# A change to a kernel

A Trainium2 kernel in Tile for eight cores. Each change is traced through the code before it is run; then its result is given, and at the end why.

## The inputs

From the reference program:

~~~python
kernel_name = 'mk_seq_preln_d1_jaxref_r4_629980'
~~~

The reference program's inputs, by name, type and shape, before any split over the cores:

~~~text
L0_attn_hidden_states: bfloat16 [4, 1024, 512]
L0_attn_q_w: bfloat16 [512, 512]
L0_attn_q_b: bfloat16 [512]
L0_attn_k_w: bfloat16 [512, 512]
L0_attn_k_b: bfloat16 [512]
L0_attn_v_w: bfloat16 [512, 512]
L0_attn_v_b: bfloat16 [512]
L0_attn_o_w: bfloat16 [512, 512]
L0_attn_o_b: bfloat16 [512]
L0_ffn_gating_w: bfloat16 [512, 8]
L0_ffn_w1: bfloat16 [8, 512, 2048]
L0_ffn_b1: bfloat16 [8, 2048]
L0_ffn_w2: bfloat16 [8, 2048, 512]
L0_ffn_b2: bfloat16 [8, 512]
~~~

## The kernel

This version passes the check below. Parts that the changes do not touch are left out, as marked.

~~~python
import concourse.bass as bass
import concourse.tile as tile
from concourse import mybir
from concourse.libnrt import PhysicalAddress
from concourse.masks import make_identity
from concourse.replica_groups import logical_to_physical_core_id
BF = mybir.dt.bfloat16
F32 = mybir.dt.float32
I32 = mybir.dt.int32
U32 = mybir.dt.uint32
ALU = mybir.AluOpType
ACT = mybir.ActivationFunctionType
AX = mybir.AxisListType
P = 128
NC = 8
ALL = [list(range(8))]
CAP = 1280
NT = CAP // P
ROUNDS = [(0, 512), (512, 896), (896, 1152), (1152, 1280)]
LAST = ROUNDS[3][0]
# ... lines 21 to 32 left out
def kernel(tc, ins, outs):
# ... lines 34 to 37 left out
    with ExitStack() as ctx:
        sb = ctx.enter_context(tc.sbuf_pool(name="sb", bufs=1))
        wk = ctx.enter_context(tc.sbuf_pool(name="wk", bufs=2))
        gp = ctx.enter_context(tc.sbuf_pool(name="gp", bufs=NT))
        at_cm = tc.sbuf_pool(name="at", bufs=1)
        at = at_cm.__enter__()
        ps = ctx.enter_context(tc.psum_pool(name="ps", bufs=6))
        ps2 = ctx.enter_context(tc.psum_pool(name="ps2", bufs=2))
        pid_v = nc.vector.partition_id()
        ctx.enter_context(tc.manual_schedule(engines={ENG.PE, ENG.DVE, ENG.Activation}))
        fin_all = sb.tile([P, 4, 8, 512], BF, name="fin_all")
        x_sb = at.tile([P, 4, 512], BF, name="x_sb")
        nc.sync.dma_start(out=x_sb[:], in_=x_in[0].rearrange("(i p) d -> p i d", p=P))
        wnat = {}
        wn_all = at.tile([P, 4, 4, 512], BF, name="wn_all")
        for n in ("k", "v", "q", "o"):
# ... lines 54 to 62 stand in the diff
        nc.sync.dma_start(out=gw[:], in_=ins["L0_ffn_gating_w"][:, :].rearrange("(c p) e -> p c e", p=P))
        b1_bf = sb.tile([P, 16], BF, name="b1_bf")
        nc.sync.dma_start(out=b1_bf[:], in_=ins["L0_ffn_b1"][0].rearrange("(m p) -> p m", p=P))
        b2_bf = sb.tile([P, 512], BF, name="b2_bf")
        nc.sync.dma_start(out=b2_bf[:], in_=ins["L0_ffn_b2"][:, :].broadcast_to([P, 512]))
        w1 = sb.tile([P, 4, 2048], BF, name="w1")
        nc.sync.dma_start(out=w1[:], in_=ins["L0_ffn_w1"][0].rearrange("(c p) h -> p c h", p=P))
        w2 = sb.tile([P, 16, 512], BF, name="w2")
        nc.sync.dma_start(out=w2[:], in_=ins["L0_ffn_w2"][0].rearrange("(c p) d -> p c d", p=P))
        ones = sb.tile([P, P], BF, name="ones")
        nc.vector.memset(ones[:], 1.0)
        neghalf = sb.tile([P, 4], F32, name="neghalf")
        nc.vector.memset(neghalf[:], -0.5)
        ident = sb.tile([P, P], BF, name="ident")
        make_identity(nc, ident[:])
        warm = ps2.tile([P, P], F32, name="warm", tag="s")
        for _ in range(48):
            nc.tensor.matmul(warm[:], lhsT=ones[:], rhs=ones[:], start=True, stop=True)
        warm_a = wk.tile([P, 4], F32, name="warm_a")
        nc.scalar.activation(out=warm_a[:], in_=neghalf[:], func=ACT.Exp)
        vaug = at.tile([P, 4, 16, 33], BF, name="vaug")
# ... lines 84 to 87 left out
        def evac(out_ap, in_ap):
            ecnt[0] += 1
            if ecnt[0] % 2:
                nc.scalar.copy(out=out_ap, in_=in_ap)
            else:
                nc.vector.tensor_copy(out=out_ap, in_=in_ap)
        def ln_stats(srcs, name):
            n = len(srcs)
            mv = wk.tile([P, n, 2], F32, name=name + "_mv")
            for k, src in enumerate(srcs):
                st = wk.tile([P, 6], F32, name=name + "_st")
                nc.vector.bn_stats(out=st[:], in_=src)
                nc.vector.bn_aggr(out=mv[:, k, :], in_=st[:])
            ve = wk.tile([P, n], F32, name=name + "_ve")
            nc.vector.tensor_scalar(out=ve[:], in0=mv[:, :, 1], scalar1=1e-5, scalar2=None, op0=ALU.add)
            rs = wk.tile([P, n], F32, name=name + "_rs")
# ... lines 104 to 106 left out
        def w_transpose(n, engines):
            wT[n] = at.tile([P, 4, 512], BF, name="wT_" + n)
            for c in range(4):
                pt = ps.tile([P, 4, P], BF, name="pt", tag="mm")
                for o in range(4):
                    nc.tensor.transpose(pt[:, o, :], wnat[n][:, o, c * P:(c + 1) * P], ident[:])
                if engines[c] == "a":
                    nc.scalar.copy(out=wT[n][:, c, :], in_=pt[:].rearrange("p a b -> p (a b)"))
                else:
                    nc.vector.tensor_copy(out=wT[n][:, c, :], in_=pt[:].rearrange("p a b -> p (a b)"))
# ... lines 117 to 137 stand in the diff
        iota_i = sb.tile([P, P], I32, name="iota_i")
        nc.gpsimd.iota(iota_i[:], pattern=[[1, P]], base=0, channel_multiplier=0)
        iota8 = sb.tile([P, 4, 8], F32, name="iota8")
        nc.gpsimd.tensor_copy(out=iota8[:], in_=iota_i[:, 0:8].unsqueeze(1).broadcast_to([P, 4, 8]))
        qb = sb.tile([P, 4], F32, name="qb")
        nc.gpsimd.tensor_copy(out=qb[:], in_=qb_bf[:])
        b1 = sb.tile([P, 16], F32, name="b1")
        nc.gpsimd.tensor_copy(out=b1[:], in_=b1_bf[:])
        notfirst = sb.tile([P, 8, 32], F32, name="notfirst")
        nc.gpsimd.memset(notfirst[:], 1.0)
        nc.gpsimd.memset(notfirst[:, :, 0:1], 0.0)
        iota_s = sb.tile([32, CAP], F32, name="iota_s")
        nc.gpsimd.iota(iota_s[:], pattern=[[1, CAP]], base=0, channel_multiplier=0, allow_small_or_imprecise_dtypes=True)
        sval = sb.tile([P, NT], F32, name="sval")
        nc.gpsimd.iota(sval[:], pattern=[[P, NT]], base=0, channel_multiplier=1, allow_small_or_imprecise_dtypes=True)
# ... lines 153 to 158 stand in the diff
            e = wk.tile([P, 512], BF, name="elu_e")
            r = wk.tile([P, 512], BF, name="elu_r")
            if bias is None:
                nc.scalar.activation(out=e[:], in_=src, func=ACT.Exp)
                nc.vector.tensor_scalar(out=r[:], in0=src, scalar1=0.0, scalar2=None, op0=ALU.max)
            else:
                nc.scalar.activation(out=e[:], in_=src, func=ACT.Exp, bias=bias)
                nc.vector.tensor_scalar(out=r[:], in0=src, scalar1=bias, scalar2=0.0, op0=ALU.add, op1=ALU.max)
            nc.vector.scalar_tensor_tensor(out=dst, in0=e[:], scalar=1.0, in1=r[:], op0=ALU.min, op1=ALU.add)
        kp = at.tile([P, 4, 512], BF, name="kp", tag="kp")
        for i in range(4):
            pk = ps.tile([P, 512], F32, name="pk", tag="mm")
            for c in range(4):
                nc.tensor.matmul(pk[:], lhsT=xnT[:, c, i * P:(i + 1) * P], rhs=wT["k"][:, c, :],
# ... lines 173 to 184 stand in the diff
            pkv = ps2.tile([32, 8, 33], F32, name="pkv", tag="s")
            for h in range(8):
                hh = g * 8 + h
                for i in range(4):
                    nc.tensor.matmul(pkv[:, h, :], lhsT=kp[:, i, hh * 32:(hh + 1) * 32], rhs=vaug[:, i, hh, :],
                                     start=(i == 0), stop=(i == 3))
            nc.vector.tensor_copy(out=kv[:, g * 264:(g + 1) * 264], in_=pkv[:].rearrange("p a b -> p (a b)"))
        kv_all = at.tile([32, 8, 16 * 33], BF, name="kv_all")
        with tc.collective(replica_groups=ALL, shared_outs=[kv_all[:]], sems=1) as cc:
            inc = cc.remote_dma_broadcast_einops(kv_all[:], kv[:], remote_sem=cc.sems[0], repeat="R p f -> S p R f")
            cc.wait_inc(cc.sems[0], inc, acquire=[kv_all[:]])
        qpT = at.tile([P, 4, 512], BF, name="qpT")
        for m in range(4):
            pq = ps.tile([P, 512], F32, name="pq", tag="mm")
            for c in range(4):
                nc.tensor.matmul(pq[:], lhsT=wT["q"][:, c, m * P:(m + 1) * P], rhs=xnT[:, c, :],
# ... lines 201 to 225 stand in the diff
        nc.vector.tensor_tensor(out=kvs[:].rearrange("p a b c -> p (a b c)").unsqueeze(1),
                                in0=kv_pair[:, bass.ds(pair, 1), 0, :],
                                in1=kv_pair[:, bass.ds(pair, 1), 1, :], op=ALU.add)
        for r in range(4):
# ... lines 230 to 243 stand in the diff
            for g in range(2):
                pn = ps.tile([P, 2, 132], F32, name="pn", tag="mm")
                for m2 in range(2):
                    m = g * 2 + m2
                    nc.tensor.matmul(pn[:, m2, :], lhsT=qpT[:, m, i * P:(i + 1) * P], rhs=bd[:, m, :], start=True, stop=True)
                nc.vector.tensor_scalar(out=z[:, 2 * g:2 * g + 2, :], in0=pn[:, :, 128:132], scalar1=1e-6, scalar2=None, op0=ALU.add)
                pa.append(pn)
            rz = wk.tile([P, 4, 4], F32, name="rz")
            nc.vector.reciprocal(out=rz[:], in_=z[:])
            an = wk.tile([P, 4, 4, 32], BF, name="an")
            for g in range(2):
                nc.vector.tensor_tensor(out=an[:, 2 * g:2 * g + 2], in0=pa[g][:, :, 0:128].rearrange("p m (r e) -> p m r e", r=4),
                                        in1=rz[:, 2 * g:2 * g + 2, :].unsqueeze(3).broadcast_to([P, 2, 4, 32]), op=ALU.mult)
            an_t[i] = an
        def s2(i):
            pt = ps.tile([P, 4, P], BF, name="pt", tag="mm")
            for m in range(4):
                nc.tensor.transpose(pt[:, m, :], an_t[i][:, m].rearrange("p r e -> p (r e)"), ident[:])
# ... lines 262 to 286 stand in the diff
                pt = ps.tile([P, 4, P], BF, name="pt", tag="mm")
# ... lines 288 to 327 stand in the diff
                cc.remote_dma_broadcast_einops(xs[h].rearrange("r p t d -> r p (t d)"),
                                               xnb[:, 2 * h:2 * h + 2, :].rearrange("p i d -> p (i d)"),
                                               remote_sem=cc.sems[2 * h], repeat="R p f -> S R p f")
                if h == 0:
                    cc.remote_dma_broadcast_einops(cum_all[:], cumT[:], remote_sem=cc.sems[1], repeat="R p f -> S p R f")
            cc.wait_inc(cc.sems[0], 16, acquire=[xs[0]])
            cc.wait_inc(cc.sems[1], 16, acquire=[cum_all[:]])
            cc.wait_inc(cc.sems[2], 16, acquire=[xs[1]])
        ptab = ps2.tile([32, 132], F32, name="ptab", tag="s")
        for c in range(8):
            nc.tensor.matmul(ptab[:, 0:128], lhsT=W1s[:, c, :], rhs=cum_all[:, c, :], start=(c == 0), stop=(c == 7))
        for c in range(8):
            nc.tensor.matmul(ptab[:, 128:129], lhsT=W2s[:, c, :], rhs=cum_all[:, c, 127:128], start=(c == 0), stop=(c == 7))
        bT = sb.tile([32, 1], F32, name="bT")
        nc.vector.tensor_copy(out=bT[:], in_=ptab[:, 128:129])
        bTi = sb.tile([32, 2], I32, name="bTi")
        nc.vector.tensor_copy(out=bTi[:, 0:1], in_=ptab[:, 128:129])
        nc.scalar.copy(out=tab[:, 0:128], in_=ptab[:, 0:128])
        eT = sb.tile([32, 1], F32, name="eT")
        nc.vector.tensor_tensor(out=eT[:], in0=bT[:], in1=ptab[:, 127:128], op=ALU.add)
        nc.vector.tensor_scalar(out=bTi[:, 1:2], in0=bTi[:, 0:1], scalar1=127, scalar2=None, op0=ALU.bitwise_and)
        nc.vector.tensor_copy(out=tab[:, 131:132], in_=bTi[:, 1:2])
        nc.vector.tensor_tensor(out=tab[:, 130:131], in0=bT[:], in1=bTi[:, 1:2], op=ALU.subtract)
# ... lines 351 to 358 stand in the diff
                                           op0=ALU.is_lt, op1=ALU.mult)
# ... lines 360 to 377 stand in the diff
        xgs = []
        for T in range(NT):
            xg = ff.tile([P, 512], BF, name=f"xg{T}")
# ... lines 381 to 386 stand in the diff
        nc.scalar.activation(out=ex[:], in_=md[:], func=ACT.Exp)
        ssum = sb.tile([P, 4], F32, name="ssum")
        nc.vector.tensor_reduce(out=ssum[:], in_=ex[:], axis=AX.X, op=ALU.add)
        rsum = sb.tile([P, 4], F32, name="rsum")
        nc.vector.reciprocal(out=rsum[:], in_=ssum[:])
        g = sb.tile([P, 4, 2], F32, name="g")
        nc.vector.tensor_tensor(out=g[:], in0=ex[:, :, 0:2], in1=rsum[:].unsqueeze(2).broadcast_to([P, 4, 2]), op=ALU.mult)
        gs = sb.tile([P, 4], F32, name="gs")
        nc.vector.tensor_reduce(out=gs[:], in_=g[:], axis=AX.X, op=ALU.add)
        nc.vector.tensor_scalar(out=gs[:], in0=gs[:], scalar1=1e-8, scalar2=None, op0=ALU.add)
# ... lines 397 to 399 left out
        nc.vector.tensor_tensor(out=wgt[:], in0=g[:], in1=gr[:].unsqueeze(2).broadcast_to([P, 4, 2]), op=ALU.mult)
        dmask = sb.tile([32, 8, 8, 4], BF, name="dmask")
        nc.vector.tensor_tensor(
            out=dmask[:],
            in0=ident[0:32, 0:32].rearrange("k (i e) -> k e i", e=8).unsqueeze(2).broadcast_to([32, 8, 8, 4]),
            in1=cum_all[:, :, 127:128].rearrange("k c o -> k o c").unsqueeze(3).broadcast_to([32, 8, 8, 4]), op=ALU.mult)
        ptot = ps2.tile([P, 256], F32, name="ptot", tag="s")
        nc.tensor.matmul(ptot[:], lhsT=ones[0:32, :], rhs=dmask[:].rearrange("k e c i -> k (e c i)"), start=True, stop=True)
        cum = sb.tile([P, 8, 32], F32, name="cum")
        nc.vector.tensor_tensor_scan(out=cum[:].rearrange("p a b -> p (a b)"), data0=notfirst[:].rearrange("p a b -> p (a b)"),
                                     data1=ptot[:], initial=0.0, op0=ALU.mult, op1=ALU.add)
        base = sb.tile([P, 8, 32], F32, name="base")
        nc.vector.tensor_tensor(out=base[:].rearrange("p a b -> p (a b)"), in0=cum[:].rearrange("p a b -> p (a b)"),
                                in1=ptot[:], op=ALU.subtract)
        ppos = ps2.tile([P, 32], F32, name="ppos", tag="s")
        nc.tensor.matmul(ppos[:], lhsT=upper[:], rhs=sel[:], start=True, stop=True)
        slo = sb.tile([P, 4, 8], F32, name="slo")
        nc.vector.tensor_copy(out=slo[:], in_=base[:, :, bass.ds(pid_v * 4, 4)].rearrange("p e i -> p i e"))
        nc.vector.tensor_tensor(out=slo[:], in0=slo[:], in1=ppos[:].rearrange("p (i e) -> p i e", e=8), op=ALU.add)
# ... lines 419 to 425 stand in the diff
        nc.vector.tensor_tensor(out=wgt[:], in0=wgt[:], in1=valid[:], op=ALU.mult)
        def yrow(dst, src, cap, nm):
            sli = sb.tile([P, 8], I32, name=nm + "sli")
            nc.vector.tensor_scalar(out=sli[:].rearrange("p (a b) -> p a b", b=2), in0=src, scalar1=cap, scalar2=None, op0=ALU.min)
            q = [sb.tile([P, 8], I32, name=f"{nm}q{j}") for j in range(4)]
            nc.vector.tensor_scalar(out=q[0][:], in0=sli[:], scalar1=127, scalar2=None, op0=ALU.bitwise_and)
            nc.vector.tensor_scalar(out=q[1][:], in0=sli[:], scalar1=7, scalar2=None, op0=ALU.logical_shift_right)
            nc.vector.tensor_scalar(out=q[2][:], in0=sli[:], scalar1=63, scalar2=None, op0=ALU.bitwise_and)
            nc.vector.tensor_scalar(out=q[3][:], in0=q[0][:], scalar1=6, scalar2=None, op0=ALU.logical_shift_right)
            f = [sb.tile([P, 8], F32, name=f"{nm}f{j}") for j in range(3)]
            nc.vector.scalar_tensor_tensor(out=f[0][:], in0=q[0][:], scalar=float(NT - 1), in1=q[1][:], op0=ALU.mult, op1=ALU.add)
            nc.vector.scalar_tensor_tensor(out=f[1][:], in0=q[2][:], scalar=2.0, in1=q[3][:], op0=ALU.mult, op1=ALU.add)
            nc.vector.scalar_tensor_tensor(out=f[1][:], in0=f[1][:], scalar=float(LAST), in1=f[0][:], op0=ALU.add, op1=ALU.subtract)
            nc.vector.tensor_scalar(out=f[2][:], in0=sli[:], scalar1=float(LAST), scalar2=None, op0=ALU.is_ge)
            nc.vector.tensor_tensor(out=f[1][:], in0=f[1][:], in1=f[2][:], op=ALU.mult)
            nc.vector.tensor_tensor(out=f[0][:], in0=f[0][:], in1=f[1][:], op=ALU.add)
            nc.vector.scalar_tensor_tensor(out=dst, in0=mif[:], scalar=float(CAP),
                                           in1=f[0][:].rearrange("p (a b) -> p a b", b=2), op0=ALU.mult, op1=ALU.add)
        scap = sb.tile([P, 1], F32, name="scap")
        nc.vector.tensor_copy(out=scap[:], in_=smax[:, bass.ds(pid_v, 1)])
        yrow(pk[:, :, 256:258], slot[:], scap[:], "a")
        yrow(pk[:, :, 260:262], slot[:], float(CAP - 1), "b")
        late = sb.tile([P, 3, 8], F32, name="late")
        for g in range(3):
            nc.vector.tensor_scalar(out=late[:, g, :], in0=cum[:, :, 8 * g + 7], scalar1=float(ROUNDS[g][1]), scalar2=None,
                                    op0=ALU.is_gt)
        flag = sb.tile([P, 1], F32, name="flag")
        nc.vector.tensor_reduce(out=flag[:], in_=late[:].rearrange("p g e -> p (g e)"), axis=AX.X, op=ALU.add)
# ... lines 454 to 536 stand in the diff
                        pa = PhysicalAddress.from_phys(_peer(arm, 0), node_id=arm.node_id_4)
                        cc.remote_dma(fin_all[:, g, 2 * me:2 * me + 2, :], fin[:], remote_sem=cc.sems[5 + g],
# ... lines 539 to 549 stand in the diff
            cc.wait_inc(cc.sems[0], 16, acquire=[X1all[:, :, :, :]])
            ps_ = pid_s % 4
            for i in range(2):
                nc.sync.dma_start(
# ... lines 554 to 560 stand in the diff
                if t < 3:
                    tr(4 + t)
                ffn2(t)
# ... lines 564 to 588 stand in the diff
                gt = []
                for k in range(2):
                    gk = gp.tile([P, 512], BF, name=f"gk{t % 2}{k}", bufs=1)
                    nc.gpsimd.indirect_dma_start(out=gk[:], out_offset=None, in_=Yr,
                                                 in_offset=bass.IndirectOffsetOnAxis(ap=rf[:, k:k + 1], axis=0))
                    gt.append(gk)
# ... lines 595 to 601 stand in the diff
~~~

## The check

Each version is built for the chip and then run in the instruction-level simulator with its race detector on. The run must end, and the outputs must be finite and agree with the reference within bounds. A version can fail by a data race, a semaphore race, a deadlock, NaN or inf, wrong values, a read of memory that it has not written, or a refusal by the build. The simulator fills memory that was never written with NaN and refuses most reads of bytes that still belong to an earlier tile. Tile gives a tile its slot at its first write; tiles of one tag take their slots in the order in which the code first writes them, while other ready work may be reordered; a deadlock over slots is found when the kernel is built. The race detector takes semaphore waits and drains, with what follows from them, as order. Queue order serves between TensorE's matmuls and transposes, except in the row-tile case below; on another engine it does not order a compute instruction's write after an earlier compute instruction's read, whatever the distance. It also counts as data races, when nothing orders them, two engines on one PSUM bank and 32-partition quadrant, reads included; two matmuls from different row tiles of one tiling mode into one bank and quadrant; and two Pool instructions in which different Q7 cores both read or both write the same 16 partitions, the cores being counted from each operand's start partition. A wait on an engine's compute instruction covers its earlier compute instructions. Most reads of SBUF or PSUM bytes last written under another tensor's name are refused, padding included.

## Change 1, to the kernel above

~~~diff
--- before.py
+++ after.py
@@ -54,9 +54,11 @@
             wnat[n] = wn_all[:, len(wnat)]
             nc.scalar.dma_start(
                 out=wnat[n], in_=ins[f"L0_attn_{n}_w"][:, :].rearrange("(o p) d -> p o d", p=P))
-        brow = at.tile([1, 3, 512], BF, name="brow")
-        for j, n in enumerate(("k", "v", "o")):
+        brow = at.tile([1, 2, 512], BF, name="brow")
+        for j, n in enumerate(("k", "o")):
             nc.sync.dma_start(out=brow[0:1, j, :], in_=ins[f"L0_attn_{n}_b"][:].unsqueeze(0))
+        vb = at.tile([P, 512], BF, name="vb")
+        nc.sync.dma_start(out=vb[:], in_=ins["L0_attn_v_b"][:].unsqueeze(0).broadcast_to([P, 512]))
         qb_bf = sb.tile([P, 4], BF, name="qb_bf")
         nc.sync.dma_start(out=qb_bf[:], in_=ins["L0_attn_q_b"][:].rearrange("(m p) -> p m", p=P))
         gw = sb.tile([P, 4, 8], BF, name="gw")
@@ -117,21 +119,22 @@
         xnT = at.tile([P, 4, 512], BF, name="xnT")
         st1 = [ln_stats([x_sb[:, i0, :], x_sb[:, i0 + 1, :]], f"ln1{i0}") for i0 in (0, 2)]
         w_transpose("k", "aaaa")
+        xns = []
         for i in range(4):
             mv, rs = st1[i // 2]
             k = i % 2
-            xn = wk.tile([P, 512], BF, name="xn")
+            xn = at.tile([P, 512], BF, name=f"xn{i}")
             nc.vector.tensor_scalar(out=xn[:], in0=x_sb[:, i, :], scalar1=mv[:, k, 0:1], scalar2=rs[:, k:k + 1],
                                     op0=ALU.subtract, op1=ALU.mult)
+            xns.append(xn)
+        for i in range(4):
             pt = ps.tile([P, 4, P], BF, name="pt", tag="mm")
             for c in range(4):
-                nc.tensor.transpose(pt[:, c, :], xn[:, c * P:(c + 1) * P], ident[:])
+                nc.tensor.transpose(pt[:, c, :], xns[i][:, c * P:(c + 1) * P], ident[:])
             if i % 2:
                 nc.vector.tensor_copy(out=xnT[:, :, i * P:(i + 1) * P], in_=pt[:])
             else:
                 nc.scalar.copy(out=xnT[:, :, i * P:(i + 1) * P], in_=pt[:])
-            if i == 1:
-                w_transpose("v", "adad")
         upper = sb.tile([P, P], BF, name="upper")
         nc.gpsimd.affine_select(out=upper[:], in_=ones[:], pattern=[[1, P]], compare_op=ALU.is_gt,
                                 fill=0.0, base=0, channel_multiplier=-1)
@@ -153,6 +156,20 @@
         smax = sb.tile([P, 8], F32, name="smax")
         for g in range(4):
             nc.gpsimd.memset(smax[:, 2 * g:2 * g + 2], float(ROUNDS[g][1] - 1))
+        tab = sb.tile([32, 132], BF, name="tab")
+        ti = sb.tile([32, 2], I32, name="ti")
+        nc.gpsimd.iota(ti[:, 0:1], pattern=[[0, 1]], base=0, channel_multiplier=1)
+        nc.vector.tensor_scalar(out=ti[:, 1:2], in0=ti[:, 0:1], scalar1=3, scalar2=None, op0=ALU.bitwise_and)
+        nc.gpsimd.tensor_copy(out=tab[:, 129:130], in_=ti[:, 1:2])
+        nc.vector.tensor_tensor(out=ti[:, 0:1], in0=ti[:, 0:1], in1=ti[:, 1:2], op=ALU.subtract)
+        nc.gpsimd.tensor_scalar(out=tab[:, 128:129], in0=ti[:, 0:1], scalar1=128.0, scalar2=None, op0=ALU.mult)
+        W1s = sb.tile([32, 8, 32], BF, name="W1s")
+        nc.gpsimd.memset(W1s[:], 0.0)
+        own_e = sb.tile([32, 4], BF, name="own_e")
+        nc.vector.tensor_copy(out=own_e[:].unsqueeze(2),
+                              in_=ident[0:32, 0:32].rearrange("k (i e) -> k i e", e=8)[:, :, bass.ds(pid_v, 1)])
+        for c in range(8):
+            nc.gpsimd.tensor_copy(out=W1s[:, c, 4 * c:4 * c + 4], in_=own_e[:])
         for g in range(4):
             nc.gpsimd.memset(fin_all[:, g], 0.0)
         def elu1(dst, src, bias=None):
@@ -173,12 +190,19 @@
                                  start=(c == 0), stop=False)
             nc.tensor.matmul(pk[:], lhsT=ones[0:1, :], rhs=brow[0:1, 0, :], start=False, stop=True)
             elu1(kp[:, i, :], pk[:])
+            if i == 0:
+                w_transpose("v", "adad")
             pv = ps.tile([P, 512], F32, name="pv", tag="mm")
             for c in range(4):
                 nc.tensor.matmul(pv[:], lhsT=xnT[:, c, i * P:(i + 1) * P], rhs=wT["v"][:, c, :],
-                                 start=(c == 0), stop=False)
-            nc.tensor.matmul(pv[:], lhsT=ones[0:1, :], rhs=brow[0:1, 1, :], start=False, stop=True)
-            nc.scalar.copy(out=vaug[:, i, :, 0:32], in_=pv[:].rearrange("p (h e) -> p h e", h=16))
+                                 start=(c == 0), stop=(c == 3))
+            nc.vector.tensor_tensor(out=vaug[:, i, :, 0:32], in0=pv[:].rearrange("p (h e) -> p h e", h=16),
+                                    in1=vb[:].rearrange("p (h e) -> p h e", h=16), op=ALU.add)
+        W2s = sb.tile([32, 8, 32], BF, name="W2s")
+        nc.vector.tensor_tensor_scan(out=W2s[:].rearrange("p a b -> p (a b)"),
+                                     data0=notfirst[0:32].rearrange("p a b -> p (a b)"),
+                                     data1=W1s[:].rearrange("p a b -> p (a b)"), initial=0.0, op0=ALU.mult, op1=ALU.add)
+        nc.vector.tensor_tensor(out=W2s[:], in0=W2s[:], in1=W1s[:], op=ALU.subtract)
         w_transpose("q", "adad")
         kv = at.tile([32, 16 * 33], BF, name="kv")
         for g in range(2):
@@ -201,25 +225,6 @@
                                  start=(c == 0), stop=(c == 3))
             elu1(qpT[:, m, :], pq[:], bias=qb[:, m:m + 1])
         w_transpose("o", "aaaa")
-        tab = sb.tile([32, 132], BF, name="tab")
-        ti = sb.tile([32, 2], I32, name="ti")
-        nc.gpsimd.iota(ti[:, 0:1], pattern=[[0, 1]], base=0, channel_multiplier=1)
-        nc.vector.tensor_scalar(out=ti[:, 1:2], in0=ti[:, 0:1], scalar1=3, scalar2=None, op0=ALU.bitwise_and)
-        nc.gpsimd.tensor_copy(out=tab[:, 129:130], in_=ti[:, 1:2])
-        nc.vector.tensor_tensor(out=ti[:, 0:1], in0=ti[:, 0:1], in1=ti[:, 1:2], op=ALU.subtract)
-        nc.gpsimd.tensor_scalar(out=tab[:, 128:129], in0=ti[:, 0:1], scalar1=128.0, scalar2=None, op0=ALU.mult)
-        W1s = sb.tile([32, 8, 32], BF, name="W1s")
-        nc.gpsimd.memset(W1s[:], 0.0)
-        own_e = sb.tile([32, 4], BF, name="own_e")
-        nc.vector.tensor_copy(out=own_e[:].unsqueeze(2),
-                              in_=ident[0:32, 0:32].rearrange("k (i e) -> k i e", e=8)[:, :, bass.ds(pid_v, 1)])
-        for c in range(8):
-            nc.gpsimd.tensor_copy(out=W1s[:, c, 4 * c:4 * c + 4], in_=own_e[:])
-        W2s = sb.tile([32, 8, 32], BF, name="W2s")
-        nc.vector.tensor_tensor_scan(out=W2s[:].rearrange("p a b -> p (a b)"),
-                                     data0=notfirst[0:32].rearrange("p a b -> p (a b)"),
-                                     data1=W1s[:].rearrange("p a b -> p (a b)"), initial=0.0, op0=ALU.mult, op1=ALU.add)
-        nc.vector.tensor_tensor(out=W2s[:], in0=W2s[:], in1=W1s[:], op=ALU.subtract)
         kvs = at.tile([32, 4, 4, 33], F32, name="kvs")
         pair = pid_v // 2
         kv_pair = kv_all[:].rearrange("p (a b) f -> p a b f", b=2)
@@ -230,14 +235,13 @@
             nc.vector.tensor_copy(out=bd[32 * r:32 * r + 32, :, 32 * r:32 * r + 32], in_=kvs[:, :, r, 0:32])
             nc.scalar.copy(out=bd[32 * r:32 * r + 32, :, 128 + r:129 + r], in_=kvs[:, :, r, 32:33])
         aT = at.tile([P, 4, 512], BF, name="aT", tag="kp")
-        x1 = at.tile([P, 4, 512], F32, name="x1")
         xnb = at.tile([P, 4, 512], BF, name="xnb")
         pk = sb.tile([P, 4, 262], I32, name="pk")
         mv2 = sb.tile([P, 4, 2], F32, name="mv2")
         rs2 = sb.tile([P, 4], F32, name="rs2")
         ve2 = sb.tile([P, 4], F32, name="ve2")
         plg = ps2.tile([P, 4, 8], F32, name="plg", tag="s")
-        an_t, lo_t = {}, {}
+        an_t, lo_t, po_t, xf_t = {}, {}, {}, {}
         def s1(i):
             z = wk.tile([P, 4, 4], F32, name="z")
             pa = []
@@ -262,25 +266,36 @@
             nc.scalar.copy(out=aT[:, :, i * P:(i + 1) * P], in_=pt[:])
         def s3(i):
             po = ps.tile([P, 512], F32, name="po", tag="mm")
-            nc.tensor.matmul(po[:], lhsT=ones[0:1, :], rhs=brow[0:1, 2, :], start=True, stop=False)
+            nc.tensor.matmul(po[:], lhsT=ones[0:1, :], rhs=brow[0:1, 1, :], start=True, stop=False)
             for m in range(4):
                 nc.tensor.matmul(po[:], lhsT=aT[:, m, i * P:(i + 1) * P], rhs=wT["o"][:, m, :],
-                                 start=False, stop=(m == 3))
-            nc.vector.tensor_tensor(out=x1[:, i, :], in0=po[:], in1=x_sb[:, i, :], op=ALU.add)
+                                 start=False, stop=False)
+            nc.tensor.matmul(po[:], lhsT=ident[:], rhs=x_sb[:, i, :], start=False, stop=True)
             st = wk.tile([P, 6], F32, name="ln2_st")
-            nc.vector.bn_stats(out=st[:], in_=x1[:, i, :])
+            nc.vector.bn_stats(out=st[:], in_=po[:])
             nc.vector.bn_aggr(out=mv2[:, i, :], in_=st[:])
             nc.vector.tensor_scalar(out=ve2[:, i:i + 1], in0=mv2[:, i, 1:2], scalar1=1e-5, scalar2=None, op0=ALU.add)
             nc.gpsimd.tensor_tensor(out=rs2[:, i:i + 1], in0=ve2[:, i:i + 1], in1=neghalf[:, 0:1], op=ALU.pow)
+            po_t[i] = po
         def s5(i):
             xf = wk.tile([P, 512], F32, name="xf")
-            nc.vector.tensor_scalar(out=xf[:], in0=x1[:, i, :], scalar1=mv2[:, i, 0:1], scalar2=rs2[:, i:i + 1],
+            nc.vector.tensor_scalar(out=xf[:], in0=po_t[i][:], scalar1=mv2[:, i, 0:1], scalar2=rs2[:, i:i + 1],
                                     op0=ALU.subtract, op1=ALU.mult)
             nc.scalar.copy(out=xnb[:, i, :], in_=xf[:])
+            nc.scalar.copy(out=pk[:].bitcast(BF)[:, i, 0:512], in_=po_t[i][:])
+            xf_t[i] = xf
+        def s5b(i):
             lo = wk.tile([P, 512], BF, name="lo")
-            eng = nc.gpsimd if i < 2 else nc.vector
-            eng.tensor_tensor(out=lo[:], in0=xf[:], in1=xnb[:, i, :], op=ALU.subtract)
+            nc.vector.tensor_tensor(out=lo[:], in0=xf_t[i][:], in1=xnb[:, i, :], op=ALU.subtract)
             lo_t[i] = lo
+        lg = sb.tile([P, 4, 8], F32, name="lg")
+        mx = sb.tile([P, 4, 8], F32, name="mx")
+        mi = sb.tile([P, 4, 8], U32, name="mi")
+        def route(i):
+            if i >= 0:
+                nc.vector.tensor_copy(out=lg[:, i, :], in_=plg[:, i, :])
+                nc.vector.max(out=mx[:, i, :], in_=lg[:, i, :])
+                nc.vector.max_index(out=mi[:, i, :], in_max=mx[:, i, :], in_values=lg[:, i, :])
         def s6(i):
             hT_ = []
             for nm, src in (("hi", xnb[:, i, :]), ("lo", lo_t[i][:])):
@@ -288,40 +303,34 @@
                 for c in range(4):
                     nc.tensor.transpose(pt[:, c, :], src[:, c * P:(c + 1) * P], ident[:])
                 tt = wk.tile([P, 4, P], BF, name="gT_" + nm)
-                if nm == "hi" or i < 2:
+                if nm == "hi":
                     nc.scalar.copy(out=tt[:], in_=pt[:])
                 else:
                     nc.vector.tensor_copy(out=tt[:], in_=pt[:])
                 hT_.append(tt)
+            route(i - 1)
             k = 0
             for tt in hT_:
                 for c in range(4):
                     nc.tensor.matmul(plg[:, i, :], lhsT=tt[:, c, :], rhs=gw[:, c, :], start=(k == 0), stop=(k == 7))
                     k += 1
         Xall = nc.dram_tensor("Xall", [8, P, 4, 512], BF)
-        s1(0); s1(1); s2(0); s1(2); s2(1); s3(0); s1(3); s2(2); s3(1); s2(3); s3(2); s5(0); s5(1); s3(3)
-        s5(2); s5(3); s6(0); s6(1); s6(2); s6(3)
-        lg = sb.tile([P, 4, 8], F32, name="lg")
-        nc.vector.tensor_copy(out=lg[:], in_=plg[:])
-        mx = sb.tile([P, 4, 8], F32, name="mx")
-        mi = sb.tile([P, 4, 8], U32, name="mi")
-        for i in range(4):
-            nc.vector.max(out=mx[:, i, :], in_=lg[:, i, :])
-            nc.vector.max_index(out=mi[:, i, :], in_max=mx[:, i, :], in_values=lg[:, i, :])
+        s1(0); s1(1); s2(0); s1(2); s2(1); s3(0); s1(3); s2(2); s3(1); s5(0); s2(3); s3(2); s5b(0); s5(1); s3(3)
+        s5b(1); s5(2); s6(0); s5b(2); s5(3); s6(1); s5b(3); s6(2); s6(3)
+        route(3)
         mif = sb.tile([P, 4, 2], F32, name="mif")
         nc.vector.tensor_copy(out=mif[:], in_=mi[:, :, 0:2])
-        oh = [sb.tile([P, 4, 8], F32, name=f"oh{k}") for k in range(2)]
-        for k in range(2):
-            nc.vector.tensor_tensor(out=oh[k][:], in0=iota8[:], in1=mif[:, :, k:k + 1].broadcast_to([P, 4, 8]),
-                                    op=ALU.is_equal)
+        ohb = sb.tile([P, 2, 4, 8], F32, name="ohb")
+        nc.vector.tensor_tensor(out=ohb[:], in0=iota8[:].unsqueeze(1).broadcast_to([P, 2, 4, 8]),
+                                in1=mif[:].rearrange("p i k -> p k i").unsqueeze(3).broadcast_to([P, 2, 4, 8]), op=ALU.is_equal)
+        oh = [ohb[:, 0], ohb[:, 1]]
         sel = sb.tile([P, 32], BF, name="sel")
-        nc.vector.tensor_tensor(out=sel[:].rearrange("p (i e) -> p i e", i=4), in0=oh[0][:], in1=oh[1][:], op=ALU.add)
+        nc.vector.tensor_tensor(out=sel[:].rearrange("p (i e) -> p i e", i=4), in0=oh[0], in1=oh[1], op=ALU.add)
         pst = ps2.tile([32, P], BF, name="pst", tag="s")
         nc.tensor.transpose(pst[:], sel[:], ident[:])
         cumT = sb.tile([32, P], BF, name="cumT")
         nc.vector.tensor_tensor_scan(out=cumT[:], data0=ones[0:32, :], data1=pst[:], initial=0.0, op0=ALU.mult, op1=ALU.add)
         cum_all = sb.tile([32, 8, P], BF, name="cum_all")
-        nc.scalar.copy(out=pk[:].bitcast(BF)[:, :, 0:512], in_=x1[:])
         xs = [Xall[:, :, 2 * h:2 * h + 2, :] for h in range(2)]
         with tc.collective(replica_groups=ALL, shared_outs=[*xs, cum_all[:]], sems=3) as cc:
             for h in range(2):
@@ -351,8 +360,10 @@
         ohT = sb.tile([32, CAP], BF, name="ohT")
         geT = sb.tile([32, CAP], BF, name="geT")
         grow = sb.tile([P, NT], I32, name="grow")
-        for t0, t1 in ((0, 3), (3, 6), (6, 9), (9, 10)):
-            n = t1 - t0
+        IG = ((0, 3), (3, 6), (6, 9), (9, 10))
+        pxs = {}
+        def idx1(q):
+            t0, t1 = IG[q]
             cs = slice(t0 * P, t1 * P)
             nc.vector.tensor_scalar(out=geT[:, cs], in0=iota_s[:, cs], scalar1=bT[:], scalar2=None, op0=ALU.is_ge)
             nc.vector.scalar_tensor_tensor(out=ohT[:, cs], in0=iota_s[:, cs], scalar=eT[:], in1=geT[:, cs],
@@ -360,18 +371,24 @@
             px = ps.tile([P, 3, 132], F32, name="px", tag="mm")
             for t in range(t0, t1):
                 nc.tensor.matmul(px[:, t - t0, :], lhsT=ohT[:, t * P:(t + 1) * P], rhs=tab[:], start=True, stop=True)
+            pxs[q] = px
+        def idx2(q):
+            t0, t1 = IG[q]
+            n = t1 - t0
+            px = pxs[q]
             rr = wk.tile([P, 3], F32, name="rr")
             nc.vector.tensor_reduce(out=rr[:, 0:n], in_=px[:, 0:n, 130:132], axis=AX.X, op=ALU.add)
-            nc.vector.tensor_tensor(out=rr[:, 0:n], in0=sval[:, t0:t1], in1=rr[:, 0:n], op=ALU.subtract)
             f = wk.tile([P, 3], F32, name="fr")
             nc.vector.tensor_reduce(out=f[:, 0:n], in_=px[:, 0:n, 128:130], axis=AX.X, op=ALU.add)
+            nc.vector.tensor_tensor(out=rr[:, 0:n], in0=sval[:, t0:t1], in1=rr[:, 0:n], op=ALU.subtract)
             cn = wk.tile([P, 3], F32, name="cn")
-            junk = wk.tile([P, P], BF, name="junk")
             for j in range(n):
+                junk = wk.tile([P, P], BF, name="junk")
                 nc.vector.tensor_scalar(out=junk[:], in0=px[:, j, 0:128], scalar1=rr[:, j:j + 1], scalar2=0.0,
                                         op0=ALU.is_le, op1=ALU.add, accum_out=cn[:, j:j + 1])
             nc.vector.scalar_tensor_tensor(out=f[:, 0:n], in0=cn[:, 0:n], scalar=4.0, in1=f[:, 0:n], op0=ALU.mult, op1=ALU.add)
             nc.vector.tensor_scalar(out=grow[:, t0:t1], in0=f[:, 0:n], scalar1=4095.0, scalar2=None, op0=ALU.min)
+        idx1(0); idx1(1); idx2(0); idx1(2); idx2(1); idx1(3); idx2(2); idx2(3)
         at_cm.__exit__(None, None, None)
         ff = ctx.enter_context(tc.sbuf_pool(name="ff", bufs=1, reuse_waits="tile"))
         Xr = Xall[:, :, :, :].rearrange("r p t d -> (r p t) d")
@@ -381,6 +398,50 @@
             nc.gpsimd.indirect_dma_start(out=xg[:], out_offset=None, in_=Xr,
                                          in_offset=bass.IndirectOffsetOnAxis(ap=grow[:, T:T + 1], axis=0))
             xgs.append(xg)
+        xT = ff.tile([P, 4, CAP], BF, name="xT")
+        hT = ff.tile([P, 16, CAP], BF, name="hT")
+        y = ff.tile([P, NT, 512], BF, name="y")
+        X1all = nc.dram_tensor("X1all", [8, P, 4, 262], I32)
+        Y = nc.dram_tensor("Yall", [8, CAP, 512], BF)
+        Yr = Y[:, :, :].rearrange("r s d -> (r s) d")
+        YA = Y[:, 0:LAST, :].rearrange("r (p t) d -> r p t d", t=NT - 1)
+        YB = Y[:, LAST:CAP, :].rearrange("r (q h) d -> r q (h d)", h=2)
+        of = out[:, :, :].rearrange("b s d -> (b s) d").rearrange("(g j p) d -> p g j d", p=P, j=8)
+        pc = ff.tile([P, 4, 2, 260], I32, name="pc")
+        rowc = sb.tile([P, 4, 2, 2], I32, name="rowc")
+        wc = sb.tile([P, 4, 2, 2], F32, name="wc")
+        ylast = ff.tile([64, 2, 512], BF, name="ylast")
+        pid_s = nc.sync.partition_id()
+        def tr(T):
+            pt = ps.tile([P, 4, P], BF, name="pt", tag="mm")
+            for d in range(4):
+                nc.tensor.transpose(pt[:, d, :], xgs[T][:, d * P:(d + 1) * P], ident[:])
+            evac(xT[:, :, T * P:(T + 1) * P], pt[:])
+        def ffn1(n0, n1, only=""):
+            n = n1 - n0
+            for hc in range(16):
+                ph = ps.tile([P, 512], F32, name="ph", tag="mm")
+                for d in range(4):
+                    nc.tensor.matmul(ph[:, 0:n], lhsT=w1[:, d, hc * P:(hc + 1) * P], rhs=xT[:, d, n0:n1],
+                                     start=(d == 0), stop=(d == 3))
+                if hc % 2 or only == "a":
+                    nc.scalar.activation(out=hT[:, hc, n0:n1], in_=ph[:, 0:n], func=ACT.Relu, bias=b1[:, hc:hc + 1])
+                else:
+                    nc.vector.tensor_scalar(out=hT[:, hc, n0:n1], in0=ph[:, 0:n], scalar1=b1[:, hc:hc + 1], scalar2=0.0,
+                                            op0=ALU.add, op1=ALU.max)
+        def ffn2(t):
+            py = ps.tile([P, 512], F32, name="py", tag="mm")
+            if t == NT - 1:
+                nc.tensor.matmul(py[:], lhsT=ones[0:1, :], rhs=b2_bf[0:1, :], start=True, stop=False)
+            for hc in range(16):
+                nc.tensor.matmul(py[:], lhsT=hT[:, hc, t * P:(t + 1) * P], rhs=w2[:, hc, :],
+                                 start=(hc == 0 and t < NT - 1), stop=(hc == 15))
+            if t < NT - 1:
+                nc.vector.tensor_tensor(out=y[:, t, :], in0=py[:], in1=b2_bf[:], op=ALU.add)
+            else:
+                nc.vector.tensor_copy(out=ylast[:, 0, :], in_=py[0:64, :])
+                nc.scalar.copy(out=ylast[:, 1, :], in_=py[64:128, :])
+        tr(0); ffn1(0, P, "a"); tr(1); ffn1(P, 2 * P, "a")
         md = sb.tile([P, 4, 8], F32, name="md")
         nc.vector.tensor_tensor(out=md[:], in0=mx[:], in1=mx[:, :, 0:1].broadcast_to([P, 4, 8]), op=ALU.subtract)
         ex = sb.tile([P, 4, 8], F32, name="ex")
@@ -419,7 +480,7 @@
         slot = sb.tile([P, 4, 2], F32, name="slot")
         for k in range(2):
             tmp = sb.tile([P, 4, 8], F32, name=f"sltmp{k}")
-            nc.vector.tensor_tensor(out=tmp[:], in0=slo[:], in1=oh[k][:], op=ALU.mult)
+            nc.vector.tensor_tensor(out=tmp[:], in0=slo[:], in1=oh[k], op=ALU.mult)
             nc.vector.tensor_reduce(out=slot[:, :, k], in_=tmp[:], axis=AX.X, op=ALU.add)
         valid = sb.tile([P, 4, 2], F32, name="valid")
         nc.vector.tensor_scalar(out=valid[:], in0=slot[:], scalar1=float(CAP), scalar2=None, op0=ALU.is_lt)
@@ -454,83 +515,43 @@
         flag_i = sb.tile([P, 1], I32, name="flag_i")
         nc.vector.tensor_copy(out=flag_i[:], in_=flag[:])
         nc.vector.tensor_copy(out=pk[:].bitcast(F32)[:, :, 258:260], in_=wgt[:])
-        xT = ff.tile([P, 4, CAP], BF, name="xT")
-        hT = ff.tile([P, 16, CAP], BF, name="hT")
-        y = ff.tile([P, NT, 512], BF, name="y")
-        X1all = nc.dram_tensor("X1all", [8, P, 4, 262], I32)
-        Y = nc.dram_tensor("Yall", [8, CAP, 512], BF)
-        Yr = Y[:, :, :].rearrange("r s d -> (r s) d")
-        YA = Y[:, 0:LAST, :].rearrange("r (p t) d -> r p t d", t=NT - 1)
-        YB = Y[:, LAST:CAP, :].rearrange("r (q h) d -> r q (h d)", h=2)
-        of = out[:, :, :].rearrange("b s d -> (b s) d").rearrange("(g j p) d -> p g j d", p=P, j=8)
-        pc = ff.tile([P, 4, 2, 260], I32, name="pc")
-        rowc = sb.tile([P, 4, 2, 2], I32, name="rowc")
-        wc = sb.tile([P, 4, 2, 2], F32, name="wc")
-        ylast = ff.tile([64, 2, 512], BF, name="ylast")
-        pid_s = nc.sync.partition_id()
-        def tr(T):
-            pt = ps.tile([P, 4, P], BF, name="pt", tag="mm")
-            for d in range(4):
-                nc.tensor.transpose(pt[:, d, :], xgs[T][:, d * P:(d + 1) * P], ident[:])
-            evac(xT[:, :, T * P:(T + 1) * P], pt[:])
-        def ffn1(n0, n1):
-            n = n1 - n0
-            for hc in range(16):
-                ph = ps.tile([P, 512], F32, name="ph", tag="mm")
-                for d in range(4):
-                    nc.tensor.matmul(ph[:, 0:n], lhsT=w1[:, d, hc * P:(hc + 1) * P], rhs=xT[:, d, n0:n1],
-                                     start=(d == 0), stop=(d == 3))
-                if hc % 2:
-                    nc.scalar.activation(out=hT[:, hc, n0:n1], in_=ph[:, 0:n], func=ACT.Relu, bias=b1[:, hc:hc + 1])
-                else:
-                    nc.vector.tensor_scalar(out=hT[:, hc, n0:n1], in0=ph[:, 0:n], scalar1=b1[:, hc:hc + 1], scalar2=0.0,
-                                            op0=ALU.add, op1=ALU.max)
-        def ffn2(t):
-            py = ps.tile([P, 512], F32, name="py", tag="mm")
-            if t == NT - 1:
-                nc.tensor.matmul(py[:], lhsT=ones[0:1, :], rhs=b2_bf[0:1, :], start=True, stop=False)
-            for hc in range(16):
-                nc.tensor.matmul(py[:], lhsT=hT[:, hc, t * P:(t + 1) * P], rhs=w2[:, hc, :],
-                                 start=(hc == 0 and t < NT - 1), stop=(hc == 15))
-            if t < NT - 1:
-                nc.vector.tensor_tensor(out=y[:, t, :], in0=py[:], in1=b2_bf[:], op=ALU.add)
-            else:
-                nc.vector.tensor_copy(out=ylast[:, 0, :], in_=py[0:64, :])
-                nc.scalar.copy(out=ylast[:, 1, :], in_=py[64:128, :])
-        with tc.collective(replica_groups=ALL, shared_outs=[X1all[:, :, :, :], Y[:, :, :], fin_all[:]], sems=9) as cc:
+        with tc.collective(replica_groups=ALL, shared_outs=[X1all[:, :, :, :], Y[:, :, :], fin_all[:]], sems=10) as cc:
             def send_y(g):
                 t0, t1 = ROUNDS[g][0] // P, ROUNDS[g][1] // P
                 if g < 3:
                     cc.remote_dma_broadcast_einops(YA[:, :, t0:t1, :].rearrange("r p t d -> r p (t d)"),
                                                    y[:, t0:t1, :].rearrange("p t d -> p (t d)"),
-                                                   remote_sem=cc.sems[1 + g], repeat="R p f -> S R p f")
+                                                   remote_sem=cc.sems[1 + g], repeat="R p f -> S R p f",
+                                                   local_sem=cc.sems[9])
                 else:
                     cc.remote_dma_broadcast_einops(YB, ylast[:].rearrange("p t d -> p (t d)"),
-                                                   remote_sem=cc.sems[1 + g], repeat="R p f -> S R p f")
+                                                   remote_sem=cc.sems[1 + g], repeat="R p f -> S R p f",
+                                                   local_sem=cc.sems[9])
             def wait_y(g):
                 t0, t1 = ROUNDS[g][0] // P, ROUNDS[g][1] // P
                 cc.wait_inc(cc.sems[1 + g], 16, acquire=[YA[:, :, t0:t1, :] if g < 3 else YB])
-            gts = {}
-            last_gather = [None]
+            gts, fins = {}, {}
             def unpack():
                 nc.gpsimd.tensor_copy(out=rowc[:], in_=pc[:, :, :, 256:258])
                 nc.gpsimd.tensor_copy(out=wc[:], in_=pc[:].bitcast(F32)[:, :, :, 258:260])
-            def gather(g):
-                for i in range(2):
-                    for k in range(2):
-                        gk = gp.tile([P, 512], BF, name=f"gk{i}{k}", bufs=1)
-                        last_gather[0] = nc.gpsimd.indirect_dma_start(
-                            out=gk[:], out_offset=None, in_=Yr,
-                            in_offset=bass.IndirectOffsetOnAxis(ap=rowc[:, g, i, k:k + 1], axis=0))
-                        gts[g, i, k] = gk
-            def combine(g):
-                fin = gp.tile([P, 2, 512], BF, name="fin", bufs=2)
-                for i in range(2):
+            def gather(g, which=((0, 0), (0, 1), (1, 0), (1, 1))):
+                for i, k in which:
+                    gk = gp.tile([P, 512], BF, name=f"gk{i}{k}", bufs=1)
+                    nc.gpsimd.indirect_dma_start(out=gk[:], out_offset=None, in_=Yr,
+                                                 in_offset=bass.IndirectOffsetOnAxis(ap=rowc[:, g, i, k:k + 1], axis=0))
+                    gts[g, i, k] = gk
+            def combine(g, rows=(0, 1)):
+                if 0 in rows:
+                    fins[g] = gp.tile([P, 2, 512], BF, name="fin", bufs=2)
+                fin = fins[g]
+                for i in rows:
                     acc = gp.tile([P, 512], F32, name="acc", bufs=2)
                     nc.vector.scalar_tensor_tensor(out=acc[:], in0=gts[g, i, 0][:], scalar=wc[:, g, i, 0:1],
                                                    in1=pc[:].bitcast(BF)[:, g, i, 0:512], op0=ALU.mult, op1=ALU.add)
                     nc.vector.scalar_tensor_tensor(out=fin[:, i, :], in0=gts[g, i, 1][:], scalar=wc[:, g, i, 1:2], in1=acc[:],
                                                    op0=ALU.mult, op1=ALU.add)
+            def send_fin(g):
+                fin = fins[g]
                 for arm in tc.SwitchCoreId([ENG.Pool], n=128):
                     me = arm.logical % NC
                     if me < 4:
@@ -539,11 +560,9 @@
                                       pid=pa.pnc, routing_id=pa.rid, dma_engine_mask=0xFFFF)
                     if me == 0:
                         cc.wait_inc(cc.sems[5 + g], 64, acquire=[fin_all[:, g]])
-            def store(g, after=None):
-                st = nc.sync.dma_start(out=of[:, g, :, :], in_=fin_all[:, g])
-                if after is not None:
-                    tc.add_manual_dep(st.ins, after.ins.name, mybir.DependencyInfo(
-                        mybir.DependencyClass.Sync, mybir.DependencyReason.DATA), reason="the last gather goes first")
+            def store(g):
+                for j in range(8):
+                    nc.sync.dma_start(out=of[:, g, j, :], in_=fin_all[:, g, j])
             cc.remote_dma_broadcast_einops(X1all[:, :, :, :].rearrange("r p i f -> r p (i f)"),
                                            pk[:].rearrange("p i f -> p (i f)"),
                                            remote_sem=cc.sems[0], repeat="R p f -> S R p f")
@@ -554,7 +573,7 @@
                     out=pc[:, :, i, :].unsqueeze(1).unsqueeze(1),
                     in_=X1all[:, :, :, :].rearrange("(g h) p (u i) f -> p h u i g f", h=2, i=2)[
                         :, bass.ds(ps_ // 2, 1), bass.ds(ps_ % 2, 1), i, :, 0:260])
-            for T in range(4):
+            for T in (2, 3):
                 tr(T)
                 ffn1(T * P, (T + 1) * P)
             for t in range(4):
@@ -564,25 +583,30 @@
             send_y(0); wait_y(0)
             ffn1(512, 896)
             unpack(); gather(0)
-            for t in range(4, 7):
-                if t < 6:
-                    tr(3 + t)
-                ffn2(t)
+            tr(7); ffn2(4)
+            combine(0); send_fin(0); store(0)
+            tr(8); ffn2(5); ffn2(6)
             send_y(1); wait_y(1)
-            combine(0); store(0)
             ffn1(896, 1152)
             gather(1)
-            tr(9)
-            ffn2(7); ffn2(8)
+            tr(9); ffn2(7)
+            combine(1); send_fin(1); store(1)
+            ffn2(8)
             send_y(2); wait_y(2)
-            combine(1); store(1)
             ffn1(1152, 1280)
             ffn2(9)
             send_y(3); gather(2); wait_y(3)
-            combine(2); gather(3); store(2, last_gather[0]); combine(3); store(3)
+            combine(2)
+            gather(3, ((0, 0),)); send_fin(2); gather(3, ((0, 1), (1, 0), (1, 1)))
+            combine(3); send_fin(3)
+            store(2); store(3)
+            for g in range(4):
+                src = y[:, ROUNDS[g][0] // P:ROUNDS[g][1] // P, :] if g < 3 else ylast[:]
+                cc.wait_inc(cc.sems[9], nc.gpsimd.remote_dma_broadcast_local_sem_inc, acquire_for_writing=[src],
+                            block_collective=True)
         with tc.If(nc.values_load(flag_i[0:1, 0:1], engines=[ENG.Pool, ENG.DVE, ENG.SP], min_val=0, max_val=24) != 0):
             for t in range(32):
-                pf = gp.tile([P, 262], I32, name="pf", bufs=2)
+                pf = gp.tile([P, 262], I32, name="pf", bufs=1)
                 nc.sync.dma_start(out=pf[:], in_=X1all[t // 4, :, t % 4, :])
                 rf = gp.tile([P, 2], I32, name="rf", bufs=2)
                 nc.gpsimd.tensor_copy(out=rf[:], in_=pf[:, 260:262])
@@ -595,7 +619,7 @@
                 acc = gp.tile([P, 512], F32, name="acc", bufs=2)
                 nc.vector.scalar_tensor_tensor(out=acc[:], in0=gt[0][:], scalar=pf[:].bitcast(F32)[:, 258:259],
                                                in1=pf[:].bitcast(BF)[:, 0:512], op0=ALU.mult, op1=ALU.add)
-                fin = gp.tile([P, 512], BF, name="finf", bufs=2)
+                fin = gp.tile([P, 512], BF, name="finf", bufs=1)
                 nc.vector.scalar_tensor_tensor(out=fin[:], in0=gt[1][:], scalar=pf[:].bitcast(F32)[:, 259:260], in1=acc[:],
                                                op0=ALU.mult, op1=ALU.add)
                 nc.sync.dma_start(out=of[:, t // 8, t % 8, :], in_=fin[:])
~~~

### Trace

1. Hunks in order, with what each touches.
- `brow` goes from three rows to two. `vb` [128,512] bf16 is loaded by broadcast.
- LN1 becomes four `xn{i}` tiles in `at`, with the transposes in a second loop. `w_transpose("v")` moves.
- `tab`, `ti`, `W1s` and `own_e` move up. `W2s` moves after the k/v loop.
- The v bias is added on VectorE.
- `x1` goes; the residual enters `po` through an identity matmul, and `po_t[i]` stays live to `s5`.
- `s5b` and `route` appear; `ohb` replaces two tiles; `idx1`/`idx2` split the index loop.
- FFN definitions and tiles 0 and 1 move before the gating arithmetic.
- The collective has `sems=10`. `send_y` takes `local_sem=cc.sems[9]`; `combine`, `send_fin` and `store` are separate.
- Four final waits appear. `pf` and `finf` get one buffer.

2. Bias rows: `brow[0:1, 0, :]` is k and `brow[0:1, 1, :]` is now o, and `s3` reads index 1. The 1-D v bias becomes [1,512], then [128,512]. `vb` is written before its read. The add has one PSUM input (`pv`) and one SBUF input, so the rule of at most one PSUM tensor input holds. The group is `start=(c == 0), stop=(c == 3)`, which is closed.

3. LN1: are the xn tiles safe? Each has its own name with `bufs=1`, is written once, and is read by its transposes. `wT["v"]` is written inside i=0 before the first `pv` matmul in PE order. All three manual engines see that order.

4. Moved constants: `ident`, `ones`, `notfirst` and `ones[0:32]` are written before. `ti` is written by Pool iota, read by VectorE, and Pool reads column 1 for `tab`; Tile links each pair. All Pool operands start at partition 0, so each core keeps its own 16 partitions. `W1s` is complete before the `W2s` scan. VectorE waits on Pool here, and Pool waits only on `ti` and `own_e`, both earlier in VectorE order, so no cycle forms.

5. PSUM slots: can held `po` tiles exhaust six? Order: `s3(0)` takes po0; `s1(3)` takes two pn and `s2(2)` one pt; `s3(1)` takes po1; `s5(0)` frees po0. At po0 + pn + pn + pt + po1 that is five even if nothing else drains. Then `s2(3)`, `s3(2)` (po2), `s5(1)` frees po1, `s3(3)`, `s5(2)`, and `s6(0)` takes two while po3 is live. Each needed release precedes the allocation in program order. No slot cycle.

6. Inside `s5`: VectorE reads `po_t[i]`, ScalarE copies `xf`, then ScalarE reads `po_t[i]`. The first ScalarE copy waits for `xf`, the output of the VectorE read, so the two reads of the bank are apart. `pk` gets words 0:256 of each i; 256:258, 258:260 and 260:262 come later, so all 262 are written before the send. Adding bf16 x through `ident` is exact into fp32.

7. `wk` rings of two: `xf` 0,1,2,3 are each read by `s5b` before the second next write. `lo2` replaces `lo0` after `s6(0)`; `lo3` replaces `lo1` after `s6(1)`. Closed.

8. `plg`: `route(i-1)` reads column i-1 while PE then writes column i in the same bank. Does `start` harm column i-1? It clears only bits, not data, and group i-1 is already finished, as the Trainium skill's PSUM page states. Tile serializes the engines on one bank of one tensor. `route(3)` covers the last column before `mif`.

9. `ohb` has three free dims with strides (0,8,1) and (1,2,0), the same rank as `dmask`; k=0,1 slices serve `sel` and `slot`. `idx1(0); idx1(1); idx2(0)...` keeps at most two `px` live. `junk` per j alternates two slots. `idx2(3)` has n=1 and writes `grow[:, 9:10]`, before the gathers.

10. FFN order: `tr(0..1)` and `ffn1` early, (2,3) in the loop, `tr(4..6)` before `ffn1(512,896)`, `tr(7)`, `tr(8)` before `ffn1(896,1152)`, `tr(9)` before the last. Every xT column is written before read. `ffn2(0..9)` each run once, before their `send_y`. Space: `x1` (8 KiB) and `wk` xn (2 KiB) go; `at` gains about 4 KiB; `gp` shrinks.

11. Tail: `gather(1)` overwrites gk slots after `combine(0)` in VectorE order; `gather(3)` follows `combine(2)`. Fin slot 0 returns in `combine(2)`, after `send_fin(0)`. Can core 0's `cc.wait_inc(cc.sems[5 + g], 64` block peers? For g=0 the peers need the round-0 Y sends, all issued earlier; for g=1 round-1 sends; g=2 and 3 come after `send_y(3)`. No cross-core cycle. The removed manual dependency placed store 2 after the last gather only for speed; `store` still follows the acquire of `fin_all[:, g]`.

12. `cc.sems[9]`: four sends increment one semaphore, and four waits at the end each take one increment. Could the first wait be met by another send's increments? All four sends are issued before it, and `wait_y(g)` proves arrival here, not this core's local completion. The DMA page warns that two DMAs in flight sharing one semaphore can fill an intermediate count. The last wait needs the full sum, and nothing writes `y` or `ylast` afterwards, so no data is harmed by an early intermediate wait. Whether the local increments of sends on one Pool queue are ordered is not shown by any printed line; this stays open as a possible semaphore race.

13. Fallback: `pf` and `finf` with one slot only serialize iterations; readers precede the next write.

14. Everything in the data flow closes. The riskiest new access is the shared local semaphore; the total of four increments is matched by four waits, with each source named in `acquire_for_writing=[src]`, and no later write depends on an intermediate count. A pass is the likelier forecast, with a semaphore race as the main alternative.

Verdict before the run: it passes the check (chance of passing: 63 in 100).

### Result

The version failed with a semaphore race.

~~~text
concourse.bass_interp.WorkerRaceCondition: Worker process crashed during simulation: 1 (exit code 1), 2 (exit code 1), 3 (exit code 1), 4 (exit code 1), 5 (exit code 1), 7 (exit code 1), 8 (exit code 1)
Worker 1 raised bass_rust.SemaphoreRace: Pool (I-2512) waits for semaphore $104 collective_3_88 >= 32, which can be met by Pool (I-1636) (incremented it to 32) and also by Pool (I-2284) (incremented it to 80): on hardware the wait may pass after either.
(The other workers' errors are in this exception's `raised`, and on stderr.)
~~~

## Trying a fix

Step 12 found it: `cc.sems[9]`, the message's `collective_3_88`, counts four unordered sends. I-2512 waits for 32, met by I-1636 at 32 or I-2284 at 80. Only a wait for the full total counts every increment; one such wait also avoids three further semaphores.

~~~diff
--- before.py
+++ after.py
@@ -601,8 +601,6 @@
             combine(3); send_fin(3)
             store(2); store(3)
-            for g in range(4):
-                src = y[:, ROUNDS[g][0] // P:ROUNDS[g][1] // P, :] if g < 3 else ylast[:]
-                cc.wait_inc(cc.sems[9], nc.gpsimd.remote_dma_broadcast_local_sem_inc, acquire_for_writing=[src],
-                            block_collective=True)
+            cc.wait_inc(cc.sems[9], 4 * nc.gpsimd.remote_dma_broadcast_local_sem_inc,
+                        acquire_for_writing=[y[:, 0:NT - 1, :], ylast[:]], block_collective=True)
         with tc.If(nc.values_load(flag_i[0:1, 0:1], engines=[ENG.Pool, ENG.DVE, ENG.SP], min_val=0, max_val=24) != 0):
             for t in range(32):
~~~

The single wait asks for four local increments, the sum of the four `send_y` calls, so no send is left uncounted and no partial sum can pass it. Columns 0 to 8 of `y` and all of `ylast` cover the four sources. The total still matches what is announced, and no later send is held. The remaining risk is a second fault in this large change that the semaphore race hid, or a wait over joined sources being treated differently; neither is likely. Chance of passing: 77 in 100.

The patched version passed the check.

The run confirms that one wait for four increments ends the semaphore race and that the build accepts the joined `y[:, 0:NT - 1, :]` with `ylast[:]`; the patched version was not run on a chip. The patch cures the fault. It gives up a separate release of each send's source, of which no printed line makes use. A local semaphore per send would be another place to mend.

## Why change 1 failed

The deciding rule is the checker's, for a wait for at least a count: an increment that the wait did not count, but that can meet it in place of one that it counted, is safe only if it is ordered after the wait or after the increments that it counted. The later sends are issued before the first wait, and nothing orders their local increments after those of an earlier send. The Trainium skill's DMA page gives the related rule that DMAs in flight on one semaphore can fill an earlier DMA's count.

Before the change `send_y` passed no `local_sem`, and the four executed waits at the end were not there.

In the failing version the last wait already needs the full sum, and no printed line writes `y` or `ylast` afterwards, the fallback included. On a chip an early intermediate wait would therefore spoil nothing (not run); only the checker objects.

The trace in hindsight. Step 12 reached the place and asked the right question: "Could the first wait be met by another send's increments?" It then answered a different one, "no data is harmed by an early intermediate wait", and left the race open. The check lists a semaphore race as a failure by itself, so harmless data could not close it.

Step 14 repeated the slip: "the total of four increments is matched by four waits" treats a matching sum as if it tied each wait to its own send. The patched version keeps the sum and drops the intermediate thresholds.

Step 11 is also loose. It asks whether `cc.wait_inc(cc.sems[5 + g], 64` blocks peers, but that form only declares a count and itself holds no engine; later accesses of `fin_all[:, g]` wait. Its conclusion of no cycle stands. Step 12 makes the same slip where it says that `wait_y(g)` proves arrival: that wait too is only declared, and later accesses of its part of `Y` wait for the count.

To carry over. When a change gives several in-flight sends one local semaphore, check every executed wait for a threshold below the full sum: if a later send's increments can meet it and are ordered neither after the wait nor after the increments that it counts, the detector reports a semaphore race even where no data depends on it.
